# A change to a kernel

A Trainium2 kernel in Tile. Each change is traced through the code before it is run; then its result is given, and at the end why.

## The reference

~~~python
import numpy as np
import jax
import jax.numpy as jnp
def _softmax(x, axis=-1):
    return jax.nn.softmax(x, axis=axis)
def _gelu(x):
    return jax.nn.gelu(x, approximate=True)
def _silu(x):
    return jax.nn.silu(x)
def _sigmoid(x):
    return jax.nn.sigmoid(x)
def _layernorm(x, axis=-1, eps=1e-5):
    m = jnp.mean(x, axis=axis, keepdims=True)
    v = jnp.var(x, axis=axis, keepdims=True)
    return (x - m) / jnp.sqrt(v + eps)
def _scatter_add(tgt, idx, src, axis=0):
    return tgt.at[idx].add(src)
def _segment_sum(src, seg, n):
    return jax.ops.segment_sum(src, seg, n)
kernel_name = 'mk_adj_resnorm_d2_adj_512_ea45e1'
def setup_inputs(seed: int = 0):
    np.random.seed(seed)
    _w = jnp.asarray
    def _rec_inputs():
        import jax
        import jax.numpy as jnp
        _gk = jax.random.key(seed)
        x = -0.0005207 + 1.001 * jax.random.normal(jax.random.fold_in(_gk, 1), (3327, 512), jnp.float32)
        _a = jax.random.bernoulli(jax.random.fold_in(_gk, 2), 0.00120228, (3327, 3327))
        _a = jnp.logical_or(_a, jnp.swapaxes(_a, -1, -2))
        _a = jnp.logical_or(_a, jnp.eye(3327, dtype=bool))
        _af = _a.astype(jnp.float32)
        adj = _af
        return x, adj
    x, adj = _rec_inputs()
    def _L0_gnn_setup():
        import jax, jax.numpy as jnp
        import numpy as np
        N, F, H, FO = (4096, 512, 4, 128)
        NEG_INF = -10000000000.0
        LRELU_ALPHA = 0.2
        key = jax.random.key(seed)
        k_x, k_a, k_w, k_as, k_an = jax.random.split(key, 5)
        X = jax.random.normal(k_x, (N, F), dtype=jnp.float32)
        A = (jax.random.uniform(k_a, (N, N)) < 0.01).astype(jnp.float32)
        A = jnp.minimum(A + jnp.eye(N, dtype=jnp.float32), 1.0)
        W = jax.random.normal(k_w, (H, F, FO), dtype=jnp.float32) * 0.05
        b = jnp.zeros((H, FO), dtype=jnp.float32)
        a_self = jax.random.normal(k_as, (H, FO), dtype=jnp.float32) * 0.05
        a_neigh = jax.random.normal(k_an, (H, FO), dtype=jnp.float32) * 0.05
        return {'X': X, 'A': A, 'W': W, 'b': b, 'a_self': a_self, 'a_neigh': a_neigh}
    _L0_gnn_all = _L0_gnn_setup()
    _L0_gnn_in = {k: v for k, v in _L0_gnn_all.items() if k in ('W', 'b', 'a_self', 'a_neigh', )}
    del _L0_gnn_all
    def _L1_gnn_setup():
        import jax, jax.numpy as jnp
        import numpy as np
        N = 6144
        D_IN = 512
        D_OUT = 512
        DENSITY = 0.005
        key = jax.random.key(seed)
        ks = jax.random.split(key, 12)
        x = jax.random.normal(ks[0], (N, D_IN), dtype=jnp.float32)
        adj_a = (jax.random.uniform(ks[1], (N, N)) < DENSITY).astype(jnp.float32)
        adj_b = (jax.random.uniform(ks[2], (N, N)) < DENSITY).astype(jnp.float32)
        W_sa = jax.random.normal(ks[3], (D_IN, D_OUT), dtype=jnp.float32) * (1.414 / np.sqrt(D_IN + D_OUT))
        a_sa = jax.random.normal(ks[4], (1, 2 * D_OUT), dtype=jnp.float32) * (1.414 / np.sqrt(1 + 2 * D_OUT))
        stdv = 1.0 / np.sqrt(D_OUT)
        W_gcnb = jax.random.uniform(ks[5], (D_IN, D_OUT), minval=-stdv, maxval=stdv, dtype=jnp.float32)
        b_gcnb = jax.random.uniform(ks[6], (D_OUT,), minval=-stdv, maxval=stdv, dtype=jnp.float32)
        s = 1.0 / np.sqrt(2 * D_IN)
        Wa = jax.random.uniform(ks[7], (1, 2 * D_IN), minval=-s, maxval=s, dtype=jnp.float32)
        ba = jax.random.uniform(ks[8], (1,), minval=-s, maxval=s, dtype=jnp.float32)
        Wb = jax.random.uniform(ks[9], (1, 2 * D_IN), minval=-s, maxval=s, dtype=jnp.float32)
        bb = jax.random.uniform(ks[10], (1,), minval=-s, maxval=s, dtype=jnp.float32)
        return {'x': x, 'adj_a': adj_a, 'adj_b': adj_b, 'W_sa': W_sa, 'a_sa': a_sa, 'W_gcnb': W_gcnb, 'b_gcnb': b_gcnb, 'Wa': Wa, 'ba': ba, 'Wb': Wb, 'bb': bb}
    _L1_gnn_all = _L1_gnn_setup()
    _L1_gnn_in = {k: v for k, v in _L1_gnn_all.items() if k in ('W_sa', 'a_sa', 'W_gcnb', 'b_gcnb', 'Wa', 'ba', 'Wb', 'bb', )}
    del _L1_gnn_all
    return {
        "x": x,
        "adj": adj,
        "L0_gnn_W": _L0_gnn_in["W"],
        "L0_gnn_b": _L0_gnn_in["b"],
        "L0_gnn_a_self": _L0_gnn_in["a_self"],
        "L0_gnn_a_neigh": _L0_gnn_in["a_neigh"],
        "L1_gnn_W_sa": _L1_gnn_in["W_sa"],
        "L1_gnn_a_sa": _L1_gnn_in["a_sa"],
        "L1_gnn_W_gcnb": _L1_gnn_in["W_gcnb"],
        "L1_gnn_b_gcnb": _L1_gnn_in["b_gcnb"],
        "L1_gnn_Wa": _L1_gnn_in["Wa"],
        "L1_gnn_ba": _L1_gnn_in["ba"],
        "L1_gnn_Wb": _L1_gnn_in["Wb"],
        "L1_gnn_bb": _L1_gnn_in["bb"],
    }
def reference(x, adj, L0_gnn_W, L0_gnn_b, L0_gnn_a_self, L0_gnn_a_neigh, L1_gnn_W_sa, L1_gnn_a_sa, L1_gnn_W_gcnb, L1_gnn_b_gcnb, L1_gnn_Wa, L1_gnn_ba, L1_gnn_Wb, L1_gnn_bb):
    import jax
    import jax.numpy as jnp
    def _L0_gnn_ref(X, A, W, b, a_self, a_neigh):
        import jax, jax.numpy as jnp
        import numpy as np
        N, F, H, FO = (4096, 512, 4, 128)
        NEG_INF = -10000000000.0
        LRELU_ALPHA = 0.2
        feats = jnp.einsum('nf,hfo->hno', X, W)
        e_s = jnp.einsum('hno,ho->hn', feats, a_self)
        e_n = jnp.einsum('hno,ho->hn', feats, a_neigh)
        logits = e_s[:, :, None] + e_n[:, None, :]
        logits = jnp.where(logits > 0, logits, LRELU_ALPHA * logits)
        logits = logits + NEG_INF * (1.0 - A)[None, :, :]
        attn = jax.nn.softmax(logits, axis=-1)
        out = jnp.einsum('hnm,hmo->hno', attn, feats)
        out = out + b[:, None, :]
        out = jnp.transpose(out, (1, 0, 2)).reshape(X.shape[0], -1)
        return jax.nn.relu(out)
    def _L1_gnn_ref(x, adj_a, adj_b, W_sa, a_sa, W_gcnb, b_gcnb, Wa, ba, Wb, bb):
        import jax, jax.numpy as jnp
        import numpy as np
        N = 6144
        D_IN = 512
        D_OUT = 512
        DENSITY = 0.005
        type_sum_a = adj_a @ x
        type_sum_b = adj_b @ x
        attn_a = jax.nn.sigmoid(jnp.concatenate([type_sum_a, x], axis=1) @ Wa.T + ba)
        attn_b = jax.nn.sigmoid(jnp.concatenate([type_sum_b, x], axis=1) @ Wb.T + bb)
        h = x @ W_sa
        Hd = h.shape[1]
        s_left = h @ a_sa[0, :Hd]
        s_right = h @ a_sa[0, Hd:]
        scores = s_left[:, None] + s_right[None, :]
        e = jnp.where(adj_a != 0, jnp.exp(-jax.nn.leaky_relu(scores, 0.01)), 0.0)
        attn = e / (jnp.sum(e, axis=1, keepdims=True) + 1e-05)
        x_a = attn @ h
        x_b = adj_b @ (x @ W_gcnb) + b_gcnb
        return jax.nn.sigmoid(attn_a * x_a + attn_b * x_b)
    x = _layernorm(x + _L0_gnn_ref(x, adj, L0_gnn_W, L0_gnn_b, L0_gnn_a_self, L0_gnn_a_neigh), axis=-1)
    x = _layernorm(x + _L1_gnn_ref(x, adj, adj, L1_gnn_W_sa, L1_gnn_a_sa, L1_gnn_W_gcnb, L1_gnn_b_gcnb, L1_gnn_Wa, L1_gnn_ba, L1_gnn_Wb, L1_gnn_bb), axis=-1)
    return x
~~~

## The kernel

This version passes the check below. Parts that the changes do not touch are left out, as marked.

~~~python
from contextlib import ExitStack
import concourse.bass as bass
import concourse.tile as tile
from concourse import mybir
from concourse.masks import make_identity
from concourse._compat import with_exitstack
F32 = mybir.dt.float32
AF = mybir.ActivationFunctionType
ALU = mybir.AluOpType
AX = mybir.AxisListType
# ... lines 11 to 18 stand in the diff
    cut = rows - rows % 16
    if cut:
# ... lines 21 to 28 stand in the diff
    xT: bass.AP,
    adj: bass.AP,
    adjT: bass.AP,
    W0: bass.AP,
    b0: bass.AP,
    a_self: bass.AP,
    a_neigh: bass.AP,
    W_sa: bass.AP,
    a_sa: bass.AP,
    W_g: bass.AP,
    b_g: bass.AP,
    Wa: bass.AP,
    ba: bass.AP,
    Wb: bass.AP,
    bb: bass.AP,
    out: bass.AP,
):
    nc = tc.nc
    N, F = x.shape
    H, _, FO = W0.shape
    KT = F // P
    NT = (N + P - 1) // P
    NFULL = N // P
    def rows(t):
        return min(P, N - t * P)
    def load_adjT(dst, t0, g, n0, nw):
        if rows(t0 + g - 1) == P:
            nc.sync.dma_start(
                dst[:, :g, :nw],
                adjT[t0 * P : (t0 + g) * P, n0 : n0 + nw].rearrange("(t p) n -> p t n", p=P),
            )
        else:
            assert g == 1
            load_rows(nc, dst[:, 0, :nw], adjT[t0 * P : N, n0 : n0 + nw], N - t0 * P)
    def groups(g):
        full = [(t, min(g, NFULL - t)) for t in range(0, NFULL, g)]
        return full + ([(NFULL, 1)] if NFULL < NT else [])
    const = ctx.enter_context(tc.tile_pool(name="const", bufs=1))
    ident = const.tile([P, P], F32, name="ident")
    make_identity(nc, ident)
    ones = const.tile([P, 32], F32, name="ones")
# ... lines 70 to 74 left out
    bias0 = const.tile([P, F], F32, name="bias0")
    nc.sync.dma_start(bias0, row_bcast(b0, F))
    bias_g = const.tile([P, F], F32, name="bias_g")
# ... lines 78 to 85 left out
    x1_pool = ctx.enter_context(tc.tile_pool(name="x1", bufs=1))
    x1 = x1_pool.tile([P, NT, F], F32, name="x1")
    def transpose_bcast(dst, col, nr):
        nc.tensor.transpose(dst, col.to_broadcast([nr, P]), ident[:nr, :nr])
    def normalise(pool, t0, tiles, stats):
        nt = len(tiles)
# ... lines 92 to 106 left out
    with tc.tile_pool(name="feats", bufs=1) as feats_pool:
        feats = feats_pool.tile([P, NT, F], F32, name="feats")
        with tc.tile_pool(name="p0", bufs=1) as p0, tc.tile_pool(name="p0s", bufs=2) as p0s, tc.tile_pool(
            name="p0ps", bufs=2, space=PSUM
        ) as ps0:
            w0 = p0.tile([P, KT, H, FO], F32, name="w0")
# ... lines 113 to 115 left out
            for s, a in enumerate((a_self, a_neigh)):
                a_row = p0s.tile([P, F], F32, tag="a_row", name=f"a_row{s}")
                nc.sync.dma_start(a_row, row_bcast(a, F))
                for k in range(KT):
                    prod = p0s.tile([P, H, FO], F32, tag="prod", name=f"prod{s}_{k}")
# ... lines 121 to 123 left out
            CH = 2 * P
            for c0 in range(0, N, CH):
                cw = min(CH, N - c0)
                xc = p0s.tile([P, KT, CH], F32, tag="xc", name=f"xc{c0}")
# ... lines 128 to 131 left out
                    pf = ps0.tile([P, F], F32, tag="pf", name=f"pf{t}")
# ... lines 133 to 140 left out
                    pr = ps0.tile([P, H, P], F32, tag="pr", name=f"pr{t}")
# ... lines 142 to 145 left out
            mx = p0.tile([P, NT, H, NC3], F32, name="mx")
            nc.vector.memset(mx, 0.0)
            MC = (N + NC3 - 1) // NC3
# ... lines 149 to 170 left out
        NB, G = 512, 4
        with tc.tile_pool(name="m0", bufs=2) as m0p, tc.tile_pool(name="m0o", bufs=1, space=PSUM) as pso, tc.tile_pool(
# ... lines 173 to 177 left out
                rr = m0p.tile([P, 2, H, NB], F32, tag="rr", name=f"rr{n0}")
# ... lines 179 to 181 left out
                        pt = pst.tile([P, H, P], F32, tag="pt", name=f"prr{t}_{s}")
# ... lines 183 to 219 left out
                sT = m0p.tile([P, NB], F32, tag="sT", name=f"sT{n0}", bufs=1)
# ... lines 221 to 223 left out
                stats = m0p.tile([P, 4, 2], F32, tag="stats", name=f"stats{n0}")
# ... lines 225 to 228 left out
                    pt = pst.tile([P, H, P], F32, tag="pt", name=f"po_t{t}")
# ... lines 230 to 241 left out
                    st6 = m0p.tile([P, 6], F32, tag="st6", name=f"st6_{t}")
# ... lines 243 to 245 left out
    hg = ctx.enter_context(tc.tile_pool(name="hg", bufs=1))
    hf = hg.tile([P, NT, F], F32, name="hf")
    gf = hg.tile([P, NT, F], F32, name="gf")
    NCOL = 6
    pc = hg.tile([P, NT, NCOL], F32, name="pc")
# ... lines 251 to 253 left out
    with tc.tile_pool(name="p1", bufs=1) as p1, tc.tile_pool(name="p1s", bufs=2) as p1s, tc.tile_pool(
        name="p1ps", bufs=2, space=PSUM
    ) as ps1:
        wsa = p1.tile([P, KT, F], F32, name="wsa")
        nc.sync.dma_start(wsa, W_sa.rearrange("(k p) o -> p k o", p=P))
        wg = p1.tile([P, KT, F], F32, name="wg")
        nc.sync.dma_start(wg, W_g.rearrange("(k p) o -> p k o", p=P))
        v1 = p1.tile([P, KT, NCOL], F32, name="v1")
        for s in range(2):
            a_row = p1s.tile([P, F], F32, tag="a_row", name=f"asa_row{s}")
            nc.sync.dma_start(a_row, row_bcast(a_sa, F, s * F))
            for k in range(KT):
                prod = p1s.tile([P, F], F32, tag="prod", name=f"sprod{s}_{k}")
                nc.vector.tensor_mul(prod, wsa[:, k], a_row)
                nc.vector.tensor_reduce(v1[:, k, s : s + 1], prod, AX.X, ALU.add)
        with nc.allow_non_contiguous_dma(reason="four vectors of 512, onto partitions"):
            for i, w in enumerate((Wa, Wb)):
                for s in range(2):
                    src = w[0:1, s * F : (s + 1) * F].rearrange("o (k p) -> p (o k)", p=P)
                    nc.sync.dma_start(v1[:, :, 2 + 2 * s + i], src)
        for t in range(NT):
            r = rows(t)
            pt = ps1.tile([P, KT, P], F32, tag="pt", name=f"x1t{t}")
            for k in range(KT):
                nc.tensor.transpose(pt[:, k, :r], x1[:r, t, k * P : (k + 1) * P], ident[:r, :r])
            xt1 = p1s.tile([P, KT, P], F32, tag="xt1", name=f"xt1_{t}")
            nc.scalar.copy(xt1[:, :, :r], pt[:, :, :r])
            pcol = ps1.tile([P, NCOL], F32, tag="pcol", name=f"pcol{t}")
            ph = ps1.tile([P, F], F32, tag="ph", name=f"ph{t}")
            pg = ps1.tile([P, F], F32, tag="pg", name=f"pg{t}")
            for k in range(KT):
                first, last = k == 0, k == KT - 1
# ... lines 286 to 295 left out
    NJ, G = 3, 4
    NB = NJ * P
    with tc.tile_pool(name="m1", bufs=2) as m1p, tc.tile_pool(name="m1o", bufs=1, space=PSUM) as pso, tc.tile_pool(
        name="m1t", bufs=2, space=PSUM
    ) as pst:
        for n0 in range(0, N, NB):
# ... lines 302 to 304 left out
            for j, t in enumerate(tiles):
                r = rows(t)
                pt = pst.tile([P, 2, P], F32, tag="pt", name=f"psr{t}")
# ... lines 308 to 310 left out
            acc = m1p.tile([P, 3, NB], F32, tag="acc", name=f"acc{n0}", bufs=1)
            nc.gpsimd.memset(acc, 0.0)
            pa = [pso.tile([P, F], F32, tag=f"pa{j}", name=f"pa{j}_{n0}") for j in range(len(tiles))]
            pb = [pso.tile([P, F], F32, tag=f"pb{j}", name=f"pb{j}_{n0}") for j in range(len(tiles))]
            for t0, g in groups(G):
                at = m1p.tile([P, G, NB], F32, tag="at", name=f"at{n0}_{t0}")
                load_adjT(at, t0, g, n0, nw)
                for t in range(t0, t0 + g):
# ... lines 319 to 327 left out
                    nc.scalar.activation(ev, ev, AF.Exp)
                    first, last = t == 0, t == NT - 1
                    for j, tn in enumerate(tiles):
                        c = slice(j * P, j * P + rows(tn))
                        nc.tensor.matmul(pa[j][: rows(tn)], e[:r, c], hf[:r, t, :], start=first, stop=last)
                        nc.tensor.matmul(
                            pb[j][: rows(tn)], at[:r, t - t0, c], gf[:r, t, :], start=first, stop=last
                        )
                    nc.vector.tensor_add(acc[:r, 0, :nw], acc[:r, 0, :nw], ev)
                    for i in range(2):
                        nc.vector.scalar_tensor_tensor(
                            acc[:r, 1 + i, :nw], a, pc[:r, t, 2 + i : 3 + i], acc[:r, 1 + i, :nw], ALU.mult, ALU.add
                        )
            stats = m1p.tile([P, 4, 2], F32, tag="stats", name=f"stats1_{n0}")
            for j, t in enumerate(tiles):
                r = rows(t)
                pd = pst.tile([P, 3], F32, tag="pt", name=f"pd1_{t}")
                for i in range(3):
                    nc.tensor.matmul(
                        pd[:r, i : i + 1], acc[:, i, j * P : j * P + r], ones[:, 0:1], start=True, stop=True
                    )
                gate = m1p.tile([P, 4], F32, tag="gate", name=f"gate{t}")
                for i in range(2):
                    nc.scalar.activation(
                        gate[:r, i : i + 1], pd[:r, 1 + i : 2 + i], AF.Sigmoid, bias=gbias[:r, t, i : i + 1]
                    )
                nc.vector.tensor_scalar_add(gate[:r, 2:3], pd[:r, 0:1], 1e-5)
                nc.vector.reciprocal(gate[:r, 2:3], gate[:r, 2:3])
                nc.vector.tensor_mul(gate[:r, 3:4], gate[:r, 0:1], gate[:r, 2:3])
                za = m1p.tile([P, F], F32, tag="za", name=f"za{t}")
                zb = m1p.tile([P, F], F32, tag="zb", name=f"zb{t}")
                nc.scalar.activation(za[:r], pa[j][:r], AF.Copy, scale=gate[:r, 3:4])
                nc.vector.tensor_add(zb[:r], pb[j][:r], bias_g[:r])
                nc.vector.scalar_tensor_tensor(za[:r], zb[:r], gate[:r, 1:2], za[:r], ALU.mult, ALU.add)
                nc.scalar.activation(za[:r], za[:r], AF.Sigmoid)
                y = x1[:r, t, :]
                nc.vector.tensor_add(y, y, za[:r])
                st6 = m1p.tile([P, 6], F32, tag="st6", name=f"st6b_{t}")
                nc.vector.bn_stats(st6[:r], y)
                nc.vector.bn_aggr(stats[:r, j, :], st6[:r])
            normalise(m1p, f"b{n0}", tiles, stats)
# ... lines 369 to 374 stand in the diff
    "adj": "adj",
    "adjT": "adj",
    "W0": "L0_gnn_W",
    "b0": "L0_gnn_b",
    "a_self": "L0_gnn_a_self",
    "a_neigh": "L0_gnn_a_neigh",
    "W_sa": "L1_gnn_W_sa",
    "a_sa": "L1_gnn_a_sa",
    "W_g": "L1_gnn_W_gcnb",
    "b_g": "L1_gnn_b_gcnb",
    "Wa": "L1_gnn_Wa",
    "ba": "L1_gnn_ba",
# ... lines 387 to 392 stand in the diff
    from concourse.bass_utils import run_bass_kernel_spmd
    nc = bacc.Bacc("TRN2", target_bir_lowering=False, num_devices=1)
# ... lines 395 to 401 stand in the diff
    out = nc.dram_tensor("out_0", shape, F32, kind="ExternalOutput").ap()
    with tile.TileContext(nc) as tc:
        gat_then_gated_gnn(tc, *args.values(), out)
    return run_bass_kernel_spmd(nc, [arrays], core_ids=[0]).results[0]["out_0"]
~~~

## The check

Each version is built for the chip and then run in the instruction-level simulator with its race detector on. The run must end, and the outputs must be finite and agree with the reference within bounds. A version can fail by a data race, a semaphore race, a deadlock, NaN or inf, wrong values, a read of memory that it has not written, or a refusal by the build. The simulator fills memory that was never written with NaN and refuses most reads of bytes that still belong to an earlier tile. Tile gives a tile its slot at its first write; tiles of one tag take their slots in the order in which the code first writes them, while other ready work may be reordered; a deadlock over slots is found when the kernel is built.

## Change 1, to the kernel above

~~~diff
--- before.py
+++ after.py
@@ -11,8 +11,21 @@
 PSUM = bass.MemoryType.PSUM
 P = 128
 LN_EPS = 1e-5
+I32 = mybir.dt.int32
 BIG = 1e30
 NEG = 1e10
+NG = (12, 14)
+S = 24
+CAPS = (23, 14, 12, 11, 10, 10, 9, 9, 8, 7, 7, 6) + (23, 14, 12, 12, 11, 10, 10, 9, 9, 8, 8, 7, 6, 5)
+LW = 32
+ND = 25
+LEVELS = 4
+U = 6
+GB = 7
+AT = 10
+PIECES = 3
+NCOL = 6
+GRP = 4
 def row_bcast(src, n, offset=0):
     return bass.AP(tensor=src.tensor, offset=src.offset + offset, ap=[[0, P], [1, n]])
 def load_rows(nc, dst, src, rows):
@@ -21,8 +34,654 @@
         nc.sync.dma_start(dst[:cut], src[:cut])
     if cut < rows:
         nc.sync.dma_start(dst[cut:rows], src[cut:rows])
+def top8(nc, pool, dst, src, width, tag, i):
+    for r in range(S // 8):
+        nc.vector.max(dst[:, 8 * r : 8 * r + 8], src)
+        if 8 * (r + 1) < S:
+            rest = pool.tile([P, width], F32, tag=f"top{tag}", name=f"top{tag}{i}_{r}", bufs=2)
+            nc.vector.match_replace(rest, dst[:, 8 * r : 8 * r + 8], src, 0.0)
+            src = rest
 @with_exitstack
-def gat_then_gated_gnn(
+def sparse_pass(
+    ctx: ExitStack,
+    tc: tile.TileContext,
+    flag: bass.AP,
+    x: bass.AP,
+    xT: bass.AP,
+    adjT: bass.AP,
+    W0: bass.AP,
+    b0: bass.AP,
+    a_self: bass.AP,
+    a_neigh: bass.AP,
+    W_sa: bass.AP,
+    a_sa: bass.AP,
+    W_g: bass.AP,
+    b_g: bass.AP,
+    Wa: bass.AP,
+    ba: bass.AP,
+    Wb: bass.AP,
+    bb: bass.AP,
+    out: bass.AP,
+):
+    nc = tc.nc
+    N, F = out.shape
+    NP = x.shape[0]
+    H, _, FO = W0.shape
+    KT = F // P
+    NT = NP // P
+    assert len(CAPS) == NT == sum(NG) and NP == N + 1
+    HC = F // 2 + H
+    ROW = F + 2 * H
+    CH = 512
+    chunks = list(range(0, NP, CH))
+    T0 = (0, NG[0])
+    ctx.enter_context(tc.manual_schedule())
+    const = ctx.enter_context(tc.tile_pool(name="const", bufs=1))
+    dram = ctx.enter_context(tc.tile_pool(name="dram", bufs=1, space=bass.MemoryType.DRAM))
+    table0 = dram.tile([NP, ROW], F32, name="table0")
+    table1 = dram.tile([NP, ROW], F32, name="table1")
+    lists = [dram.tile([n * P, LW], I32, name=f"lists{i}") for i, n in enumerate(NG)]
+    def scatter(group, dst, rows, src, last=None):
+        put = nc.gpsimd.indirect_dma_start(
+            out=dst, out_offset=bass.IndirectOffsetOnAxis(ap=rows, axis=0), in_=src, in_offset=None,
+            bounds_check=last, oob_is_err=last is None,
+        ).ins
+        tc.declare_no_dep(put, group=group, reason="their rows are disjoint")
+        tc.add_to_no_dep_group(group, put)
+    x1a = ctx.enter_context(tc.tile_pool(name="x1a", bufs=1))
+    x1 = [x1a.tile([P, NG[0], ROW], F32, name="x1a"), None]
+    srt = [const.tile([P, n, LW], I32, name=f"srt{i}") for i, n in enumerate(NG)]
+    ident = const.tile([P, P], F32, name="ident")
+    ones = const.tile([P, P], F32, name="ones")
+    bias0 = const.tile([P, F], F32, name="bias0")
+    bias_g = const.tile([P, F], F32, name="bias_g")
+    bias6 = const.tile([P, NCOL], F32, name="bias6")
+    v1 = const.tile([P, KT, NCOL], F32, name="v1")
+    def place(j):
+        return (0, j) if j < NG[0] else (1, j - NG[0])
+    def own(j):
+        g, i = place(j)
+        return srt[g][:, i, S : S + 1]
+    def row1(j):
+        g, i = place(j)
+        return x1[g][:, i, :]
+    p0 = tc.alloc_tile_pool(name="p0", bufs=1, side="right")
+    psl = tc.alloc_tile_pool(name="psl", bufs=1, space=PSUM, side="right")
+    pj = tc.alloc_tile_pool(name="pj", bufs=1, side="left")
+    psf = tc.alloc_tile_pool(name="psf", bufs=2, space=PSUM, side="left")
+    w0 = pj.tile([P, KT, 2, HC], F32, name="w0")
+    for h in range(H):
+        nc.sync.dma_start(
+            w0[:, :, h // 2, (h % 2) * FO : (h % 2 + 1) * FO], W0[h].rearrange("(k p) o -> p k o", p=P)
+        )
+    a_rows = []
+    for s, a in enumerate((a_neigh, a_self)):
+        a_row = pj.tile([P, F], F32, name=f"a_row{s}")
+        nc.scalar.dma_start(a_row, row_bcast(a, F))
+        a_rows.append(a_row)
+    xcs = {}
+    def load_x(i):
+        if i < len(chunks):
+            c0 = chunks[i]
+            cw = min(CH, NP - c0)
+            xc = xcs[i] = pj.tile([P, KT, CH], F32, tag="xc", name=f"xc{c0}", bufs=3)
+            nc.scalar.dma_start(xc[:, :, :cw], xT[:, c0 : c0 + cw].rearrange("(k p) n -> p k n", p=P))
+    load_x(0)
+    load_x(1)
+    wsa0 = pj.tile([P, KT, F], F32, name="wsa0")
+    nc.scalar.dma_start(wsa0, W_sa.rearrange("(k p) o -> p k o", p=P))
+    asa_rows = []
+    for s in range(2):
+        a_row = pj.tile([P, F], F32, name=f"asa_row{s}")
+        nc.scalar.dma_start(a_row, row_bcast(a_sa, F, s * F))
+        asa_rows.append(a_row)
+    load_x(2)
+    with nc.allow_non_contiguous_dma(reason="four vectors of 512, onto partitions"):
+        for i, w in enumerate((Wa, Wb)):
+            for s in range(2):
+                src = w[0:1, s * F : (s + 1) * F].rearrange("o (k p) -> p (o k)", p=P)
+                nc.scalar.dma_start(v1[:, :, 3 * s + 1 + i], src)
+    nc.scalar.dma_start(bias0, row_bcast(b0, F))
+    nc.scalar.dma_start(bias_g, row_bcast(b_g, F))
+    nc.gpsimd.memset(bias6, 0.0)
+    nc.scalar.dma_start(bias6[:, 4:5], row_bcast(ba, 1))
+    nc.scalar.dma_start(bias6[:, 5:6], row_bcast(bb, 1))
+    halves = []
+    for m0, m1 in ((0, 16), (16, NT)):
+        ms = [m0 + 4 * c + s for s in range(4) for c in range(4) if m0 + 4 * c + s < m1]
+        halves.append(ms)
+    pairs_of = []
+    for ms in halves:
+        left = list(ms)
+        while left:
+            a = left.pop(0)
+            b = left.pop(0) if left and left[0] > a else None
+            pairs_of.append((a, b))
+    loaded = {}
+    def load_adj(i):
+        c0 = chunks[i]
+        cw = min(CH, NP - c0)
+        rows = adjT.rearrange("(t p) n -> p t n", p=P)
+        for a, b in pairs_of:
+            at = p0.tile([P, 2, CH], F32, tag="at", name=f"at{c0}_{a}", bufs=AT)
+            if b is None:
+                nc.sync.dma_start(at[:, 0, :cw], rows[:, a, c0 : c0 + cw])
+            else:
+                nc.sync.dma_start(at[:, :, :cw], rows[:, a : b + 1 : b - a, c0 : c0 + cw])
+                loaded[i, b] = at[:, 1, :cw]
+            loaded[i, a] = at[:, 0, :cw]
+    for i in range(len(chunks)):
+        load_adj(i)
+    nc.vector.memset(ones, 1.0)
+    make_identity(nc, ident)
+    pow2 = p0.tile([P, 4, 32], F32, name="pow2")
+    nc.gpsimd.memset(pow2, 0.0)
+    pq = p0.tile([P, 8], I32, name="pq")
+    nc.gpsimd.iota(pq, pattern=[[-16, 8]], base=0, channel_multiplier=1)
+    inside = p0.tile([P, 8], F32, name="inside")
+    nc.vector.tensor_scalar(inside, pq, 0, None, ALU.is_ge)
+    upto = p0.tile([P, 8], F32, name="upto")
+    nc.vector.tensor_scalar(upto, pq, 15, None, ALU.is_le)
+    nc.vector.tensor_mul(inside, inside, upto)
+    nc.vector.tensor_scalar(pq, pq, 127 + 8, None, ALU.add)
+    nc.vector.tensor_scalar(pq, pq, 23, None, ALU.logical_shift_left)
+    for s in range(4):
+        nc.vector.tensor_mul(pow2[:, s, 8 * s : 8 * s + 8], inside, pq.bitcast(F32))
+    blk = p0.tile([P, 2], F32, name="blk")
+    nc.gpsimd.iota(
+        blk, pattern=[[P, 2]], base=0, channel_multiplier=1, allow_small_or_imprecise_dtypes=True
+    )
+    NM = max(NG)
+    degs = p0.tile([P, ND, NM], F32, name="degs")
+    nc.gpsimd.iota(
+        degs, pattern=[[-1, ND], [0, NM]], base=ND - 1, channel_multiplier=0,
+        allow_small_or_imprecise_dtypes=True,
+    )
+    before = p0.tile([P, P], F32, name="before")
+    nc.gpsimd.memset(before, 1.0)
+    nc.gpsimd.affine_select(
+        before, before, pattern=[[1, P]], compare_op=ALU.is_gt, fill=0.0, base=0, channel_multiplier=-1
+    )
+    all1 = p0.tile([P, ND * NM], F32, name="all1")
+    nc.gpsimd.memset(all1, 1.0)
+    st = p0.tile([P, NT, LW], I32, name="st")
+    nc.gpsimd.memset(st, 0)
+    nc.gpsimd.iota(st[:, :, S], pattern=[[P, NT]], base=0, channel_multiplier=1)
+    zrow = p0.tile([1, ROW], F32, name="zrow")
+    nc.gpsimd.memset(zrow, 0.0)
+    nc.gpsimd.memset(zrow[:, F : F + 1], BIG)
+    nc.gpsimd.dma_start(table1[N:NP, :], zrow)
+    nrow = p0.tile([1, ROW], F32, name="nrow")
+    nc.gpsimd.memset(nrow, 0.0)
+    nc.gpsimd.memset(nrow[:, F : F + H], -BIG)
+    over = p0.tile([P, NT, S], F32, name="over")
+    nc.gpsimd.memset(over, 0.0)
+    for j, c in enumerate(CAPS):
+        nc.gpsimd.memset(over[:, j, c:S], 1.0)
+    nc.gpsimd.memset(x1[0][:, :, F + NCOL : ROW], 0.0)
+    for s in range(2):
+        for hh in range(2):
+            prod = pj.tile([P, KT, 2, FO], F32, tag="prod", name=f"prod{s}_{hh}", bufs=2)
+            nc.vector.tensor_mul(
+                prod,
+                w0[:, :, hh, 0 : 2 * FO].rearrange("p k (h o) -> p k h o", h=2),
+                a_rows[s][:, hh * 2 * FO : (hh + 1) * 2 * FO]
+                .rearrange("p (k h o) -> p k h o", k=1, h=2)
+                .to_broadcast([P, KT, 2, FO]),
+            )
+            nc.vector.tensor_reduce(w0[:, :, s, 2 * FO + 2 * hh : 2 * FO + 2 * hh + 2], prod, AX.X, ALU.add)
+    for s in range(2):
+        for k in range(KT):
+            prod = pj.tile([P, F], F32, tag="prod1", name=f"sprod{s}_{k}", bufs=2)
+            nc.gpsimd.tensor_mul(prod, wsa0[:, k], asa_rows[s])
+            nc.vector.tensor_reduce(v1[:, k, 3 - 3 * s : 4 - 3 * s], prod, AX.X, ALU.add)
+    lst = p0.tile([P, NT, S], F32, name="lst")
+    ovf = p0.tile([P, NT, 3], F32, name="ovf")
+    deg = [p0.tile([P, n], F32, name=f"deg{i}") for i, n in enumerate(NG)]
+    valid = p0.tile([P, NT, S], F32, name="valid")
+    def features(t):
+        i = t * P // CH
+        xc = xcs[i]
+        o = t * P - chunks[i]
+        pf = psf.tile([P, 2, 512], F32, tag="pf", name=f"pf{t}")
+        for k in range(KT):
+            for hh in range(2):
+                nc.tensor.matmul(
+                    pf[:, hh, :HC], xc[:, k, o : o + P], w0[:, k, hh, :], start=(k == 0), stop=(k == KT - 1)
+                )
+        row = pj.tile([P, ROW], F32, tag="row", name=f"row{t}", bufs=4)
+        nc.scalar.copy(row[:, 0:F].rearrange("p (h o) -> p h o", h=2), pf[:, :, 0 : F // 2])
+        nc.scalar.copy(row[:, F:ROW].rearrange("p (h o) -> p h o", h=2), pf[:, :, F // 2 : HC])
+        nc.scalar.copy(st[:, t, S + 1 : S + 1 + H].bitcast(F32), pf[:, 1, F // 2 : HC])
+        if (t + 1) * P % CH == 0:
+            load_x(i + 3)
+        nc.gpsimd.dma_start(table0[t * P : (t + 1) * P, :], row)
+        if t == NT - 1:
+            nc.gpsimd.dma_start(table0[N:NP, F : F + H], nrow[:, F : F + H])
+    def list_pieces(i):
+        c0 = chunks[i]
+        cw = min(CH, NP - c0)
+        nt = cw // P
+        t0 = c0 // P
+        g, l0 = place(t0)
+        pc = psl.tile([P, 2, CH], F32, tag="pc", name=f"pc{c0}")
+        v = p0.tile([P, 2, CH], F32, tag="v", name=f"v{c0}", bufs=2)
+        for half, ms in enumerate(halves):
+            for m in ms:
+                c, s = (m - 16 * half) // 4, (m - 16 * half) % 4
+                nc.tensor.matmul(
+                    pc[32 * c : 32 * c + 32, half, :cw], pow2[:, s, :], loaded[i, m],
+                    start=(s == 0), stop=(m + 1 not in ms or s == 3),
+                )
+            rows = 32 * ((len(ms) + 3) // 4)
+            nc.scalar.activation(
+                v[:rows, half, :cw], pc[:rows, half, :cw], AF.Identity, bias=blk[:rows, half : half + 1]
+            )
+        widths = [32 * ((len(ms) + 3) // 4) for ms in halves]
+        yield
+        ent = p0.tile([P, 4, S], F32, tag="ent", name=f"ent{c0}", bufs=2)
+        for j in range(nt):
+            pv = psl.tile([P, 2 * P], F32, tag="pv", name=f"pv{t0 + j}", bufs=2)
+            for half, w in enumerate(widths):
+                nc.tensor.transpose(
+                    pv[:, half * P : half * P + w], v[:w, half, j * P : (j + 1) * P], ident[:w, :w]
+                )
+            top8(nc, p0, ent[:, j, :], pv[:, : P + widths[1]], P + widths[1], "v", t0 + j)
+            if j < nt - 1:
+                yield
+        ei = p0.tile([P, 4, S], I32, tag="ei", name=f"ei{c0}")
+        nc.vector.tensor_copy(ei[:, :nt], ent[:, :nt])
+        nb = p0.tile([P, 4, S], I32, tag="nb", name=f"nb{c0}")
+        nc.vector.tensor_scalar(nb[:, :nt], ei[:, :nt], 255, 4, ALU.bitwise_and, ALU.logical_shift_left)
+        nc.vector.tensor_scalar(ei[:, :nt], ei[:, :nt], 8, None, ALU.logical_shift_right)
+        code = p0.tile([P, 4, S], F32, tag="code", name=f"code{c0}")
+        nc.vector.tensor_copy(code[:, :nt], ei[:, :nt])
+        nbf = p0.tile([P, 4, S], F32, tag="nbf", name=f"nbf{c0}")
+        nc.vector.tensor_scalar(nbf[:, :nt], nb[:, :nt], -126, None, ALU.add)
+        cand = p0.tile([P, 4, LEVELS, S], F32, tag="cand", name=f"cand{c0}")
+        bits = p0.tile([P, 4, S], I32, tag="bits", name=f"bits{c0}")
+        for lv in range(LEVELS):
+            nc.vector.tensor_scalar(bits[:, :nt], code[:, :nt].bitcast(I32), 23, None, ALU.logical_shift_right)
+            nc.vector.tensor_add(cand[:, :nt, lv, :], nbf[:, :nt], bits[:, :nt])
+            nc.vector.scalar_tensor_tensor(
+                cand[:, :nt, lv, :], code[:, :nt], 0.0, cand[:, :nt, lv, :], ALU.is_gt, ALU.mult
+            )
+            nc.vector.tensor_scalar(bits[:, :nt], code[:, :nt].bitcast(I32), 0x7F800000, None, ALU.bitwise_and)
+            nc.vector.tensor_sub(code[:, :nt], code[:, :nt], bits[:, :nt].bitcast(F32))
+        nc.vector.tensor_reduce(ovf[:, t0 : t0 + nt, 0], code[:, :nt], AX.X, ALU.max)
+        nc.vector.tensor_scalar(ovf[:, t0 : t0 + nt, 1], ent[:, :nt, S - 1], -255.0, None, ALU.add)
+        yield
+        for j in range(nt):
+            top8(nc, p0, lst[:, t0 + j, :], cand[:, j].rearrange("p l s -> p (l s)"), LEVELS * S, "c", t0 + j)
+        nc.vector.tensor_copy(ovf[:, t0 : t0 + nt, 2], lst[:, t0 : t0 + nt, S - 1])
+        some = p0.tile([P, 4, S], F32, tag="some", name=f"some{c0}")
+        nc.vector.tensor_scalar(some[:, :nt], lst[:, t0 : t0 + nt], 0.0, None, ALU.is_gt)
+        nc.vector.tensor_reduce(deg[g][:, l0 : l0 + nt], some[:, :nt], AX.X, ALU.add)
+        nc.vector.tensor_scalar(some[:, :nt], some[:, :nt], float(-(N + 1)), float(N), ALU.mult, ALU.add)
+        nc.vector.tensor_add(st[:, t0 : t0 + nt, 0:S], some[:, :nt], lst[:, t0 : t0 + nt])
+        yield
+    def rank(g):
+        n = NG[g]
+        w = ND * n
+        oh = p0.tile([P, ND, NM], F32, tag="oh", name=f"oh{g}")[:, :, :n]
+        nc.vector.tensor_tensor(
+            oh, degs[:, :, :n], deg[g].rearrange("p (o t) -> p o t", o=1).to_broadcast([P, ND, n]), ALU.is_equal
+        )
+        ohc = p0.tile([P, ND * NM], F32, tag="ohc", name=f"ohc{g}")[:, :w]
+        nc.vector.tensor_copy(ohc.rearrange("p (v t) -> p v t", v=ND), oh)
+        pr = psl.tile([P, 2, CH], F32, tag="pc", name=f"pr{g}")
+        nc.tensor.matmul(pr[:, 0, :w], ones, ohc, start=True, stop=True)
+        nc.tensor.matmul(pr[:, 1, :w], before, ohc, start=True, stop=True)
+        tots = p0.tile([P, ND * NM], F32, tag="tots", name=f"tots{g}")[:, :w]
+        nc.vector.tensor_copy(tots, pr[:, 0, :w])
+        cum = p0.tile([P, ND * NM], F32, tag="cum", name=f"cum{g}")[:, :w]
+        nc.vector.tensor_tensor_scan(cum, all1[:, :w], tots, 0.0, ALU.mult, ALU.add)
+        nc.vector.tensor_sub(cum, cum, tots)
+        nc.vector.tensor_add(cum, cum, pr[:, 1, :w])
+        nc.vector.tensor_mul(cum, cum, ohc)
+        rk = p0.tile([P, NM], F32, tag="rk", name=f"rk{g}")
+        nc.vector.tensor_reduce(rk[:, :n], cum.rearrange("p (v t) -> p t v", v=ND), AX.X, ALU.add)
+        ranki = p0.tile([P, NM], I32, tag="ranki", name=f"ranki{g}", bufs=2)
+        nc.vector.tensor_copy(ranki[:, :n], rk[:, :n])
+        return ranki
+    def sort(g, ranki, queue):
+        for t in range(NG[g]):
+            scatter(f"lists{g}", lists[g][:, :], ranki[:, t : t + 1], st[:, T0[g] + t, :])
+        queue.dma_start(srt[g], lists[g].rearrange("(t p) w -> p t w", p=P))
+    def covered():
+        for g, n in enumerate(NG):
+            nc.vector.tensor_scalar(valid[:, T0[g] : T0[g] + n, :], srt[g][:, :, 0:S], N, None, ALU.is_lt)
+        bad = p0.tile([P, 4], F32, name="bad")
+        nc.vector.tensor_reduce(bad[:, 0:1], ovf, AX.XY, ALU.max)
+        nc.vector.tensor_scalar(bad[:, 0:1], bad[:, 0:1], 0.0, None, ALU.is_gt)
+        nc.vector.tensor_mul(over, over, valid)
+        nc.vector.tensor_reduce(bad[:, 1:2], over, AX.XY, ALU.max)
+        nc.vector.tensor_reduce(bad[:, 2:3], valid[:, :, 0], AX.X, ALU.add)
+        nc.vector.tensor_scalar(bad[:, 2:3], bad[:, 2:3], -1.0, float(NT), ALU.mult, ALU.add)
+        nc.vector.tensor_reduce(bad[:, 3:4], bad[:, 0:3], AX.X, ALU.add)
+        pb = psl.tile([P, 2, CH], F32, tag="pc", name="pbad")
+        nc.tensor.matmul(pb[:, 0, 0:1], ones, bad[:, 3:4], start=True, stop=True)
+        nc.vector.tensor_scalar(flag, pb[0:1, 0, 0:1], -1.0, None, ALU.add)
+    ts = iter(range(NT))
+    def more(n):
+        for _ in range(n):
+            t = next(ts, None)
+            if t is not None:
+                features(t)
+    NC0 = NG[0] * P // CH
+    assert NG[0] * P % CH == 0
+    more(5)
+    for i in range(NC0):
+        for step, _ in enumerate(list_pieces(i)):
+            more((2, 1, 1, 1, 0, 0)[step])
+    ranki = rank(0)
+    sort(0, ranki, nc.gpsimd)
+    more(NT)
+    def later_lists():
+        for i in range(NC0, len(chunks)):
+            yield from list_pieces(i)
+        ranki = rank(1)
+        yield
+        sort(1, ranki, nc.sync)
+        yield
+        covered()
+        yield
+    psf.release()
+    pj.release()
+    gp = ctx.enter_context(tc.tile_pool(name="gp", bufs=1))
+    m0 = ctx.enter_context(tc.tile_pool(name="m0", bufs=2))
+    ps = ctx.enter_context(tc.tile_pool(name="ps", bufs=1, space=PSUM))
+    def gather(table, j):
+        n = (CAPS[j] + U - 1) // U
+        w = (CAPS[j] + n - 1) // n
+        g, i = place(j)
+        got = []
+        for s0 in range(0, CAPS[j], w):
+            m = min(w, CAPS[j] - s0)
+            buf = gp.tile([P, U, ROW], F32, tag="g", name=f"g_{nc.next_id()}", bufs=GB)
+            for s in range(s0, s0 + m):
+                nc.gpsimd.indirect_dma_start(
+                    out=buf[:, s - s0, :], out_offset=None, in_=table[:, :],
+                    in_offset=bass.IndirectOffsetOnAxis(ap=srt[g][:, i, s : s + 1], axis=0),
+                )
+            got.append((s0, m, buf))
+        return got
+    def stats(pool, y, mv):
+        st6 = pool.tile([P, 6], F32, tag="st6", name=f"st6_{nc.next_id()}")
+        nc.vector.bn_stats(st6, y)
+        nc.vector.bn_aggr(mv, st6)
+    def rsqrt(pool, mv, n, tag):
+        v = pool.tile([P, GRP], F32, tag="rv", name=f"rv{tag}")[:, :n]
+        r = pool.tile([P, GRP], F32, tag="rr", name=f"rr{tag}")[:, :n]
+        t = pool.tile([P, GRP], F32, tag="rt", name=f"rt{tag}")[:, :n]
+        d = pool.tile([P, GRP], F32, tag="rd", name=f"rd{tag}")[:, :n]
+        nc.vector.tensor_scalar(v, mv[:, :n, 1], LN_EPS, None, ALU.add)
+        nc.vector.tensor_scalar(t.bitcast(I32), v.bitcast(I32), 1, None, ALU.logical_shift_right)
+        nc.vector.tensor_scalar(r.bitcast(I32), t.bitcast(I32), -1.0, float(0x5F3759DF), ALU.mult, ALU.add)
+        for _ in range(3):
+            nc.vector.tensor_mul(t, r, r)
+            nc.vector.scalar_tensor_tensor(t, t, -0.5, v, ALU.mult, ALU.mult)
+            nc.vector.scalar_tensor_tensor(r, t, 1.5, r, ALU.add, ALU.mult)
+        nc.vector.scalar_tensor_tensor(d, mv[:, :n, 0], -1.0, r, ALU.mult, ALU.mult)
+        return r, d
+    class Norm:
+        def __init__(self, pool, tag, ends):
+            self.pool, self.tag, self.ends = pool, tag, ends
+            self.first, self.mv = 0, None
+        def add(self, k, y):
+            if self.mv is None:
+                self.mv = self.pool.tile([P, GRP, 2], F32, tag="mv", name=f"mv{self.tag}{k}")
+            stats(self.pool, y, self.mv[:, k - self.first, :])
+            if k not in self.ends:
+                return None
+            n = k - self.first + 1
+            done = (self.first, *rsqrt(self.pool, self.mv, n, f"{self.tag}{k}"))
+            self.first, self.mv = k + 1, None
+            return done
+    first = list(range(NG[0]))
+    order0 = first[-2:][::-1] + first[:-2] + list(range(NG[0], NT))
+    got, ws, accs = {}, {}, {}
+    def own_x(j):
+        nc.gpsimd.indirect_dma_start(
+            out=row1(j)[:, 0:F], out_offset=None, in_=x, in_offset=bass.IndirectOffsetOnAxis(ap=own(j), axis=0)
+        )
+    def weigh_a(j):
+        c = CAPS[j]
+        g, i = place(j)
+        w = ws[j] = m0.tile([P, S, H], F32, tag="w", name=f"w{j}", bufs=3)
+        es = srt[g][:, i : i + 1, S + 1 : S + 1 + H].bitcast(F32)
+        for s0, n, buf in got[j]:
+            nc.vector.tensor_add(w[:, s0 : s0 + n, :], buf[:, :n, F : F + H], es.to_broadcast([P, n, H]))
+        nc.vector.scalar_tensor_tensor(w[:, :c], w[:, :c], 0.2, w[:, :c], ALU.mult, ALU.max)
+        mx = m0.tile([P, 1, H], F32, tag="mx", name=f"mx{j}")
+        nc.vector.tensor_reduce(mx[:, 0, :], w[:, :c].rearrange("p s h -> p h s"), AX.X, ALU.max)
+        nc.vector.tensor_sub(w[:, :c], w[:, :c], mx.to_broadcast([P, c, H]))
+        nc.scalar.activation(w[:, :c], w[:, :c], AF.Exp)
+    def weigh_b(j):
+        c, w = CAPS[j], ws[j]
+        den = m0.tile([P, 1, H], F32, tag="den", name=f"den{j}")
+        nc.vector.tensor_reduce(den[:, 0, :], w[:, :c].rearrange("p s h -> p h s"), AX.X, ALU.add)
+        nc.vector.reciprocal(den, den)
+        nc.vector.tensor_mul(w[:, :c], w[:, :c], den.to_broadcast([P, c, H]))
+    def attend(j):
+        w = ws[j]
+        acc = accs[j] = ps.tile([P, F], F32, tag="acc", name=f"acc{j}", bufs=2)
+        nc.tensor.matmul(acc, ident, bias0, start=True, stop=False)
+        for s0, n, buf in got[j]:
+            for s in range(s0, s0 + n):
+                gv = buf[:, s - s0, 0:F].rearrange("p (h o) -> p h o", h=H)
+                if s % 3 == 2:
+                    for h in range(H):
+                        nc.scalar.activation(gv[:, h, :], gv[:, h, :], AF.Copy, scale=w[:, s, h : h + 1])
+                else:
+                    nc.vector.tensor_tensor(
+                        gv, gv, w[:, s, :].rearrange("p (h o) -> p h o", o=1).to_broadcast([P, H, FO]), ALU.mult
+                    )
+                nc.tensor.matmul(acc, ident, buf[:, s - s0, 0:F], start=False, stop=(s == CAPS[j] - 1))
+    turned = {}
+    def publish1(j, scale, shift):
+        nc.scalar.activation(row1(j)[:, 0:F], row1(j)[:, 0:F], AF.Identity, scale=scale, bias=shift)
+        pt = turned[j] = ps.tile([P, KT, P], F32, tag="pt", name=f"x1t{j}")
+        for k in range(KT):
+            nc.tensor.transpose(pt[:, k, :], row1(j)[:, k * P : (k + 1) * P], ident)
+    def publish2(j):
+        xt1 = m0.tile([P, KT, P], F32, tag="xt1", name=f"xt1_{j}")
+        nc.scalar.copy(xt1, turned[j])
+        pcol = turned[j] = ps.tile([P, NCOL], F32, tag="pcol", name=f"pcol{j}")
+        for k in range(KT):
+            nc.tensor.matmul(pcol, xt1[:, k, :], v1[:, k, :], start=(k == 0), stop=(k == KT - 1))
+    def publish3(j):
+        nc.vector.tensor_add(row1(j)[:, F : F + NCOL], turned[j], bias6)
+    def publish4(j):
+        scatter("table1", table1[:, :], own(j), row1(j), N - 1)
+    for j in order0[: NG[0]]:
+        own_x(j)
+    lag = later_lists()
+    norm = Norm(m0, "n0", {3, 7, 11, 15, 19, 22, 24, 25})
+    AHEAD = 2
+    for i in range(AHEAD):
+        got[order0[i]] = gather(table0, order0[i])
+    weigh_a(order0[0])
+    weigh_b(order0[0])
+    todo = [[], [], [], []]
+    i = 0
+    x1b = None
+    lists_left = sum(2 + 3 + min(4, (NP - c) // P) - 1 - 1 for c in chunks[NC0:]) + 3
+    while i < NT or i == NT or any(todo):
+        if x1b is None and i + AHEAD >= NG[0]:
+            for _ in lag:
+                pass
+            psl.release()
+            p0.release()
+            x1b = ctx.enter_context(tc.tile_pool(name="x1b", bufs=1, side="right"))
+            x1[1] = x1b.tile([P, NG[1], ROW], F32, name="x1b")
+            nc.vector.memset(x1[1][:, :, F + NCOL : ROW], 0.0)
+        if i + AHEAD < NT:
+            j = order0[i + AHEAD]
+            if j >= NG[0]:
+                own_x(j)
+            got[j] = gather(table0, j)
+        for j in todo[3]:
+            publish4(j)
+        todo[3] = []
+        for j in todo[2]:
+            publish3(j)
+        todo[3], todo[2] = todo[2], []
+        for j in todo[1][:1]:
+            publish2(j)
+        todo[2], todo[1] = todo[1][:1], todo[1][1:]
+        for j, scale, shift in todo[0][:1]:
+            publish1(j, scale, shift)
+            todo[1].append(j)
+        todo[0] = todo[0][1:]
+        if i < NT:
+            attend(order0[i])
+        if 0 < i <= NT:
+            j = order0[i - 1]
+            y = row1(j)[:, 0:F]
+            nc.vector.scalar_tensor_tensor(y, accs[j], 0.0, y, ALU.max, ALU.add)
+            done = norm.add(i - 1, y)
+            if done:
+                k0, scale, shift = done
+                todo[0] += [
+                    (order0[k], scale[:, k - k0 : k - k0 + 1], shift[:, k - k0 : k - k0 + 1]) for k in range(k0, i)
+                ]
+        if i + 1 < NT:
+            weigh_a(order0[i + 1])
+        for _ in range(PIECES):
+            next(lag, None)
+        if i + 1 < NT:
+            weigh_b(order0[i + 1])
+        i += 1
+    w1 = ctx.enter_context(tc.tile_pool(name="w1", bufs=1, side="right"))
+    m1 = ctx.enter_context(tc.tile_pool(name="m1", bufs=2))
+    ps1 = ctx.enter_context(tc.tile_pool(name="ps1", bufs=1, space=PSUM, side="right"))
+    wsa = w1.tile([P, KT, F], F32, name="wsa")
+    nc.sync.dma_start(wsa, W_sa.rearrange("(k p) o -> p k o", p=P))
+    wg = w1.tile([P, KT, F], F32, name="wg")
+    nc.sync.dma_start(wg, W_g.rearrange("(k p) o -> p k o", p=P))
+    by_len = sorted(range(NT), key=lambda j: CAPS[j])
+    mid = by_len[4:]
+    order = by_len[:2]
+    while mid:
+        order.append(mid.pop())
+        if mid:
+            order.append(mid.pop(0))
+    order += by_len[2:4][::-1]
+    ew, gates, sums, plain, proj, zs = {}, {}, {}, {}, {}, {}
+    def weights_a(j):
+        c = CAPS[j]
+        e = ew[j] = m1.tile([P, S], F32, tag="e", name=f"e{j}", bufs=3)
+        gate = gates[j] = m1.tile([P, 12], F32, tag="gate", name=f"gate{j}", bufs=5)
+        for s0, n, g in got[j]:
+            nc.vector.tensor_scalar(e[:, s0 : s0 + n], g[:, :n, F], row1(j)[:, F + 3 : F + 4], None, ALU.add)
+        nc.vector.scalar_tensor_tensor(e[:, :c], e[:, :c], 0.01, e[:, :c], ALU.mult, ALU.max)
+        nc.scalar.activation(e[:, :c], e[:, :c], AF.Exp, scale=-1.0, accum_out=gate[:, 2:3])
+        for i, (s0, n, g) in enumerate(got[j]):
+            nc.vector.tensor_reduce(
+                gate[:, 4 + 2 * i : 6 + 2 * i], g[:, :n, F + 1 : F + 3].rearrange("p s i -> p i s"), AX.X, ALU.add
+            )
+        nc.vector.tensor_add(gate[:, 0:2], gate[:, 4:6], row1(j)[:, F + 4 : F + 6])
+        for i in range(1, len(got[j])):
+            nc.vector.tensor_add(gate[:, 0:2], gate[:, 0:2], gate[:, 4 + 2 * i : 6 + 2 * i])
+        nc.scalar.activation(gate[:, 0:2], gate[:, 0:2], AF.Tanh, scale=0.5)
+    def weights_b(j):
+        c, e, gate = CAPS[j], ew[j], gates[j]
+        nc.vector.tensor_scalar(gate[:, 2:3], gate[:, 2:3], 1e-5, None, ALU.add)
+        nc.vector.tensor_scalar(gate[:, 0:2], gate[:, 0:2], 0.5, 0.5, ALU.mult, ALU.add)
+        nc.vector.reciprocal(gate[:, 2:3], gate[:, 2:3])
+        nc.vector.tensor_scalar(e[:, :c], e[:, :c], gate[:, 2:3], gate[:, 0:1], ALU.mult, ALU.mult)
+    def pairs(n):
+        return (3 * n) // 8
+    def weighted(j):
+        e = ew[j]
+        sw = sums[j] = m1.tile([P, F], F32, tag="sw", name=f"sw{j}")
+        for s0, n, g in got[j]:
+            for i in range(n):
+                s = s0 + i
+                if s == 0:
+                    nc.vector.tensor_scalar(sw, g[:, 0, 0:F], e[:, 0:1], None, ALU.mult)
+                else:
+                    nc.vector.scalar_tensor_tensor(sw, g[:, i, 0:F], e[:, s : s + 1], sw, ALU.mult, ALU.add)
+                if i < 2 * pairs(n) and i % 2:
+                    nc.vector.tensor_add(g[:, i, 0:F], g[:, i - 1, 0:F], g[:, i, 0:F])
+    def plain_rows(j, paired):
+        rows = []
+        for s0, n, g in got[j]:
+            k = 2 * pairs(n)
+            rows += [g[:, i, 0:F] for i in (range(1, k, 2) if paired else range(k, n))]
+        return rows
+    def plain_sum(j, paired):
+        if not paired:
+            plain[j] = ps.tile([P, F], F32, tag="acc", name=f"acc1_{j}", bufs=2)
+        rows = plain_rows(j, paired)
+        last = paired or not plain_rows(j, True)
+        for i, row in enumerate(rows):
+            nc.tensor.matmul(
+                plain[j], ident, row, start=(not paired and i == 0), stop=(last and i == len(rows) - 1)
+            )
+    def turn(j, half):
+        src = sums[j] if half == 0 else zs[j, "sp"]
+        pt = (ps, ps1)[half].tile([P, KT, P], F32, tag="pt", name=f"pt{half}_{j}")
+        for k in range(KT):
+            nc.tensor.transpose(pt[:, k, :], src[:, k * P : (k + 1) * P], ident)
+        sT = zs[j, half] = m1.tile([P, KT, P], F32, tag=f"sT{half}", name=f"sT{half}_{j}")
+        nc.scalar.copy(sT, pt)
+    def project(j, half):
+        sT, wt = zs[j, half], (wsa, wg)[half]
+        if half == 0:
+            proj[j] = ps1.tile([P, F], F32, tag="po", name=f"po{j}", bufs=2)
+        for k in range(KT):
+            nc.tensor.matmul(proj[j], sT[:, k, :], wt[:, k, :], start=(half + k == 0), stop=(half + k == KT))
+    norm = Norm(m1, "n1", {3, 7, 11, 15, 19, 22, 24, 25})
+    at_ = lambda i: order[i] if 0 <= i < NT else None
+    for i in range(3):
+        got[at_(i)] = gather(table1, at_(i))
+    weights_a(at_(0))
+    weights_b(at_(0))
+    for i in range(NT + 2):
+        j, j1, jp, jpp = at_(i), at_(i + 1), at_(i - 1), at_(i - 2)
+        if at_(i + 3) is not None:
+            got[at_(i + 3)] = gather(table1, at_(i + 3))
+        if jp is not None:
+            sp = zs[jp, "sp"] = m1.tile([P, F], F32, tag="sp", name=f"sp{jp}")
+            nc.scalar.activation(sp, plain[jp], AF.Copy, scale=gates[jp][:, 1:2])
+        if jpp is not None:
+            za = zs[jpp] = m1.tile([P, F], F32, tag="za", name=f"za{jpp}", bufs=GRP + 2)
+            nc.vector.scalar_tensor_tensor(za, bias_g, gates[jpp][:, 1:2], proj[jpp], ALU.mult, ALU.add)
+            nc.scalar.activation(za, za, AF.Tanh, scale=0.5)
+        if jp is not None:
+            turn(jp, 0)
+        if j is not None:
+            plain_sum(j, False)
+            weighted(j)
+        if jp is not None:
+            project(jp, 0)
+            turn(jp, 1)
+        if j is not None:
+            plain_sum(j, True)
+        if jp is not None:
+            project(jp, 1)
+        if j1 is not None:
+            weights_a(j1)
+        done = None
+        if jpp is not None:
+            za = zs[jpp]
+            nc.vector.scalar_tensor_tensor(za, za, 0.5, row1(jpp)[:, 0:F], ALU.mult, ALU.add)
+        if j1 is not None:
+            weights_b(j1)
+        if jpp is not None:
+            done = norm.add(i - 2, zs[jpp])
+        if done:
+            k0, scale, shift = done
+            for k in range(k0, i - 1):
+                z = zs[order[k]]
+                nc.scalar.activation(
+                    z, z, AF.Identity, scale=scale[:, k - k0 : k - k0 + 1], bias=shift[:, k - k0 : k - k0 + 1]
+                )
+                scatter("out", out, own(order[k]), z, N - 1)
+@with_exitstack
+def dense_pass(
     ctx: ExitStack,
     tc: tile.TileContext,
     x: bass.AP,
@@ -369,6 +1028,13 @@
             for t in tiles:
                 r = rows(t)
                 nc.gpsimd.dma_start(out[t * P : t * P + r, :], x1[:r, t, :])
+def gat_then_gated_gnn(tc, x, xT, adj, adjT, W0, b0, a_self, a_neigh, *rest):
+    N = adj.shape[0]
+    with tc.tile_pool(name="flag", bufs=1) as pool:
+        flag = pool.tile([1, 1], I32, name="flag")
+        sparse_pass(tc, flag, x, xT, adjT, W0, b0, a_self, a_neigh, *rest)
+        with tc.If(tc.nc.values_load(flag[0:1, 0:1]) > 0):
+            dense_pass(tc, x[:N], xT[:, :N], adj, adjT[:N, :N], W0, b0, a_self, a_neigh, *rest)
 _INS = {
     "x": "x",
     "xT": "x",
@@ -387,6 +1053,7 @@
     "Wb": "L1_gnn_Wb",
     "bb": "L1_gnn_bb",
 }
+_PADDED = {"x": (0,), "xT": (1,), "adjT": (0, 1)}
 def kernel(**inputs):
     import numpy as np
     import concourse.bacc as bacc
@@ -395,7 +1062,10 @@
     arrays, args = {}, {}
     for name, source in _INS.items():
         a = np.asarray(inputs[source])
-        a = np.ascontiguousarray(a.T if name in ("xT", "adjT") else a)
+        a = a.T if name in ("xT", "adjT") else a
+        if name in _PADDED:
+            a = np.pad(a, [(0, -n % P if d in _PADDED[name] else 0) for d, n in enumerate(a.shape)])
+        a = np.ascontiguousarray(a)
         arrays[f"in_{name}"] = a
         args[name] = nc.dram_tensor(f"in_{name}", a.shape, mybir.dt.from_np(a.dtype), kind="ExternalInput").ap()
     shape = np.asarray(inputs["x"]).shape
~~~

### Trace

1. The diff, in order.
 - Constants: `NG = (12, 14)`, `S = 24`, `CAPS` (26 entries), `LW = 32`, `AT = 10`, `GB = 7`.
 - `top8`: rounds of `max` and `match_replace`, scratch tags `topv` and `topc`.
 - `sparse_pass`: DRAM tables `table0`, `table1`, `lists`; SBUF pools `x1a`, `const`, `p0`, `pj`, then `gp`, `m0`, `x1b`, `w1`, `m1`; PSUM pools `psl`, `psf`, then `ps`, `ps1`.
 - Setup constants: `pow2`, `pq`, `inside`, `upto`, `blk`, `degs`, `before`, `st`, `over`.
 - `features`, `list_pieces`, `rank`, `sort`, `covered`, then the two gather layers.
 - The old kernel becomes `dense_pass`, run under `tc.If(... > 0)` on `flag`.
 - Host: `_PADDED` pads x, xT and adjT from 3327 to 3328.

2. Sizes. N = 3327 and NP = 3328 = 26·128, so NT = 26 = 12 + 14 and the assert holds. Chunks of 512 number 7, the last 256 wide. NC0 = 1536/512 = 3.

3. PSUM. In phase one `pc` takes 2 banks, `pv` 2, and `pf` 2 × 2, which makes 8. `ps` (acc 2, pt 1, pcol 1) enters after `psf.release()`, which again makes 8. Later `ps1` adds 3 after `psl` is gone. This fits.

4. SBUF at the tightest point of `sparse_pass`, with `p0` and `gp` both live, in bytes.
 - flag 32, x1a 24960, const 8576: 33568.
 - p0: at 40960; pow2, pq, inside, upto and blk 640; degs, before and all1 3328; st 3328; zrow and nrow 4160; over, lst and valid 7488; ovf and deg 448; v 8192; ent 768; six 384-byte tags 2304; cand 1536; the top tags 2560; oh, ohc, tots and cum 5632; rk, ranki and bad 224. Sum 81568.
 - gp: 7·6·520·4 = 87360. m0: w 1152, xt1 4096, the small tags about 512, so 5760.
 - Total 208256 against about 212992. It fits, with about 4500 to spare.

5. Slots of tag `at`. The pairs per chunk are 8 + 6 = 14 over 10 slots. The order (0,4), (8,12), (1,5) ... matches the matmul order of `halves`, and the sync queue holds only w0 ahead of these loads. `sort(1, ranki, nc.sync)` comes after all of them. No cycle is found.

6. Feature columns. `w0[..., s, 256 + 2hh : ...]` puts the four a_neigh columns in half 0 and the four a_self columns in half 1. `row[:, F:ROW]` is then neighbour first, self second, and `st[:, t, S+1 : S+5]` takes the self part. This agrees with the use in `weigh_a`.

7. What must `pow2` hold? For matmul m with s = m % 4, column 8s + q must hold 2^(8 + p − 16q) for p in 16q..16q+15 and zero elsewhere. `pq` comes from `iota(pq, pattern=[[-16, 8]], base=0, channel_multiplier=1)`, so pq[p, q] = p − 16q. `inside` is 1 for 0 ≤ pq ≤ 15 and 0 otherwise, and is taken before `pq` changes.

8. Next, `tensor_scalar(pq, pq, 127 + 8, None, ALU.add)` and `logical_shift_left` by 23, both over all 128 × 8 entries. By hand:
 - p = 0, q = 0: 135 << 23 is the float 2^8, as wanted.
 - p = 15, q = 0: 150 << 23 is 2^23, as wanted.
 - p = 0, q = 7: 23 << 23 is 2^−104, a harmless finite number.
 - p = 127, q = 0: 262 << 23 keeps 0x83000000 in 32 bits, a tiny negative, harmless.
 - p = 120, q = 0: 120 + 135 = 255, and 255 << 23 = 0x7F800000, which is the bit pattern of +inf.

9. Does anything mask that entry before arithmetic? The only mask is `nc.vector.tensor_mul(pow2[:, s, 8 * s : 8 * s + 8], inside, pq.bitcast(F32))`. At p = 120, q = 0 it computes 0.0 · inf, which is NaN. It is a multiply and not a select, so the zero in `inside` does not remove the infinity. The earlier memset of `pow2` is overwritten there, and no later line writes `pow2`. So pow2[120, s, 8s] is NaN for s = 0..3. For q ≥ 1 the value 120 would need p = 136, so only one partition is affected.

10. How far does it spread? `nc.tensor.matmul(pc[32*c : 32*c+32, half, :cw], pow2[:, s, :], loaded[i, m], ...)` contracts over p. Output row 32c + 8s takes NaN · adj[120, n] for every column n, and NaN · 0 is still NaN. With c = 0, s = 0, row 0 of `pc` is NaN in all 512 columns of chunk 0. Rows 8, 16 and 24 and their likes in other quadrants follow. The activation with bias `blk` copies NaN into `v`, the transposes put it into `pv`, and `top8` runs on it. The first NaN stands in `pow2` itself, before any list exists.

11. Could the dense fallback rescue the output? `flag` is computed from these same lists. Even if the fallback ran and overwrote `out`, the NaN has already been produced on the way. The indices drawn from NaN codes may also go out of range in the indirect DMAs, but later.

12. The remaining places, briefly.
 - `list_pieces`: each quadrant starts at s = 0 and the zero region is bank × quadrant, so column tiles do not clear each other. With finite codes, code·256 + blk stays below 2^24. cand = 16·blk + b + 1, and `st` gives the index or N. The arithmetic is right.
 - `rank`: w = 300 and 350, both under 512; `before` keeps k < m. Ranks are unique.
 - `covered`: the pad row alone makes one missing first entry, sum 1, flag 0.
 - Sentinels: −BIG gives exp 0 in layer one and +BIG gives exp(−1e30) = 0 in layer two.
 - Buffers of `g`: `gather` for order0[2] fills 1 + 2 + 4 = 7 slots, and the later ones wait on attends that need nothing behind them on the GpSimd queue.
 - Norm tags with 2 slots: the last group (loop i = 26) waits for the scalar `publish1` of position 22 at i = 27. That activation follows only a copy into `xt1` whose slot is free, so it goes ahead.

13. Weighing. Capacity, slots, banks and the sorting scheme close. The multiply of a zero mask by a bit-built infinity at partition 120 does not close. It is deterministic on every schedule, and it comes in setup before any table or list is read. The out-of-range indices it may cause come later. The forecast is NaN on the way.

Verdict before the run: it produces NaN or inf (chance of passing: 6 in 100).

### Result

The version produced NaN or inf.

~~~text
NonfiniteError: pq_327 has 1 nonfinite elements, 0.09765625%
~~~

## Trying a fix

Steps 8 and 9 found this fault: the one nonfinite element of `pq_327` is entry (120, 0), and 0.09765625% is 1 of `pq`'s 128 × 8 = 1024 entries. The message names the infinite operand, before the NaN in `pow2`. The repair must keep every built exponent finite.

~~~diff
--- before.py
+++ after.py
@@ -184,4 +184,5 @@
     nc.vector.tensor_scalar(upto, pq, 15, None, ALU.is_le)
     nc.vector.tensor_mul(inside, inside, upto)
+    nc.vector.tensor_scalar(pq, pq, 15, None, ALU.bitwise_and)
     nc.vector.tensor_scalar(pq, pq, 127 + 8, None, ALU.add)
     nc.vector.tensor_scalar(pq, pq, 23, None, ALU.logical_shift_left)
~~~

After the mask `pq` holds p mod 16, so exponents run from 135 to 150 and every float is finite. Entries that `inside` keeps were already 0 to 15 and stay unchanged; the others are multiplied by zero. No tile is added. The remaining risk is a later fault in the lists, the scatters or the gather layers, which the early stop hid. The bit extraction in `list_pieces` stays finite, which favours a pass. Chance of passing: 73 in 100.

The patched version passed the check.

The pass confirms the cause and shows that no later fault stopped this run; the patched version was not run on a chip. The patch cures the fault: masked entries become finite before the multiply, and kept weights do not change. It costs one `tensor_scalar` on `pq` and gives up no overlap and no part of the change. Capping `pq` at 15 from above, after `upto`, would leave fields from 23 to 150 and also do.

## Why change 1 failed

The check stopped at the infinite operand itself, as the message puts it; for the values the rule is fp32 arithmetic applied to the code: a multiply by zero does not mask an infinity. The Vector engine page of the Trainium skill gives fp32 compute; 0 · inf = NaN is the ordinary IEEE result. With it, a chip would carry NaN through `pow2` into the contraction from which the neighbour lists are made, so it would be harmed (not run). Before the change, the printed lines built no float from an exponent field.

The trace in hindsight. The forecast was right, by the real cause. Steps 8 and 9 decided it, and they hold.

Recounted and agreeing: 208256 bytes, 8 PSUM banks, 14 pairs per chunk, 1 + 2 + 4 = 7 gather slots. Step 12 (sentinels, ranks) closed doubts that the failing run left open. The patched version keeps those lines as they were, so the check accepts them. No second fault showed.

To carry over. Where floats are built by shifting an exponent field and unwanted entries are then masked by a multiply, check the field over the whole tile, masked entries included: any entry whose eight exponent bits are all ones is inf or NaN, and a multiply by zero turns it into NaN, not zero.
